# A change to a kernel

A Trainium2 kernel in raw Bass. Each change is traced through the code before it is run; then its result is given, and at the end why.

## The inputs

From the reference program:

~~~python
kernel_name = 'mk_cond_seq_d2_seqx_r2_87fb6e'
~~~

The reference program's inputs, by name, type and shape:

~~~text
x: float32 [8, 512, 512]
cond_2048: float32 [8, 1024]
mask_BxSx1_fk1: float32 [8, 512, 1]
mask_BxS_ik0: int32 [8, 512]
L0_cond_ln_w: float32 [512]
L0_cond_ln_b: float32 [512]
L0_cond_Wq: float32 [512, 512]
L0_cond_bq: float32 [512]
L0_cond_Wk: float32 [512, 512]
L0_cond_bk: float32 [512]
L0_cond_Wv: float32 [512, 512]
L0_cond_bv: float32 [512]
L0_cond_W_emb: float32 [1024, 1024]
L0_cond_b_emb: float32 [1024]
L0_cond_ln2_w: float32 [512]
L0_cond_ln2_b: float32 [512]
L0_cond_W_out: float32 [512, 512]
L0_cond_b_out: float32 [512]
L1_cond_norm_scale: float32 [512]
L1_cond_norm_bias: float32 [512]
L1_cond_Wq: float32 [512, 512]
L1_cond_bq: float32 [512]
L1_cond_Wk: float32 [512, 512]
L1_cond_bk: float32 [512]
L1_cond_Wv: float32 [512, 512]
L1_cond_bv: float32 [512]
L1_cond_film_emb_W: float32 [1024, 1024]
L1_cond_film_emb_b: float32 [1024]
L1_cond_film_norm_scale: float32 [512]
L1_cond_film_norm_bias: float32 [512]
L1_cond_film_out_W: float32 [512, 512]
L1_cond_film_out_b: float32 [512]
~~~

## The kernel

This version passes the check below. Parts that the changes do not touch are left out, as marked.

~~~python
from contextlib import ExitStack
import concourse.bass as bass
from concourse import mybir
P = 128
LAYERS = 2
B, S, D, E = 8, 512, 512, 1024
T = S // P
C = D // P
KE = E // P
UNITS = LAYERS * B
LAST = UNITS - 1
HEADS = (8, 16)
EPS = 1e-5
RING = 6
HALF = P // 2
UP = 2.0**13
# ... lines 17 to 22 left out
EXP_BITS = 0x7F800000
# ... lines 24 to 26 left out
I32 = mybir.dt.int32
# ... lines 28 to 30 left out
LN_W, LN_B, B_K, LN2_W, LN2_B, B_EMB = 0, 4, 8, 12, 16, 20
COLS = 28
V_BOUND, FILM = 4, 5
XR = 4
K_, V_, Q_, O_ = range(4)
PREPARED = ((K_, Q_, V_, O_), (K_, V_, Q_, O_))
# ... lines 37 to 40 left out
def tiles_of(name, unit, which=range(4)):
# ... lines 42 to 55 left out
def bank_of(name, i, unit):
    if name in "VQ":
        name = "first" if (name == "V") != (unit in Q_FIRST) else "second"
    elif name == "O" and unit >= LAST - 1:
# ... lines 60 to 70 left out
        for before in reversed(PLACES[:here]):
# ... lines 72 to 76 left out
def build(nc, x_d, emb_d, mask0_d, mask1_d, w_d, bias_d, wemb_d, cols_d, ident_d, blocks_d, out_d):
    with ExitStack() as ctx:
        def sb(name, shape, dt):
            return ctx.enter_context(nc.sbuf_tensor("sb_" + name, shape, dt))
        def sem(name):
            return ctx.enter_context(nc.semaphore(name))
# ... lines 83 to 109 left out
        cols = sb("cols", [P, LAYERS, COLS], F32)
# ... lines 111 to 124 left out
        ln_up = sb("ln_up", [P, LAYERS, 4, C], F32)
        peak_all = sb("peak_all", [P, LAYERS, 8], F32)
        scale_up = sb("scale_up", [P, LAYERS, 8], F32)
        scale_down = sb("scale_down", [P, LAYERS, 8], F32)
# ... lines 129 to 166 left out
        def y_at(t):
            at = t % 2 * C * HALF
            return ring_banks[:, BANKS["Y"][t // 2 * 2]:BANKS["Y"][t // 2 * 2] + 2, at:at + C * HALF]
# ... lines 170 to 193 left out
        film_part = [slice(c * 32, c * 32 + 32) for c in range(C)]
# ... lines 195 to 202 left out
        def xu(u):
            at = u % XR * T
            return x[:, at:at + T, :]
        def xt(u, t):
            return x[:, u % XR * T + t, :]
        w_hi = ([w[:] for w in w_hi0], [w_hi1[:, m] for m in range(3)] + [w_hi0[K_][:]])
        w_lo = ([w[:] for w in w_lo0], [w_lo1[:, m] for m in range(3)] + [w_lo0[K_][:]])
# ... lines 210 to 215 left out
        def sum_at(n):
            return film_ps[:, 2 * P + n:2 * P + n + 1]
        def tanh_at(unit, t):
            return tanh[:, t % 2, :] if unit == LAST else (att_ps[:].rearrange("p c n -> p (c n)"), film_ps[:])[t % 2]
        shift_ps = {(0, K_): ring[4], (0, Q_): ring[5]}
        def shift_at(layer, m):
            return shift_ps.get((layer, m), att_ps[:].rearrange("p c n -> p (c n)"))
        def shift_rows(layer, m):
            if layer == 0:
                return tanh[:, 0] if m == V_ else rows_now[:, int(m == Q_)]
            return rows_now[:, 0]
        x0_loaded = [sem(f"x0_loaded{t}") for t in range(T)]
        x_loaded = [sem(f"x_loaded{i}") for i in range(XR)]
        emb_loaded, cols_loaded, ident_loaded, blocks_loaded = sem("emb_loaded"), sem("cols_loaded"), sem("ident_loaded"), sem("blocks_loaded")
        v_column_loaded, mask_stored = sem("v_column_loaded"), sem("mask_stored")
        row_bias_loaded = [sem(f"row_bias_loaded{i}") for i in range(LAYERS)]
        wk_loaded = [sem(f"wk_loaded{c}") for c in range(C)]
        w_loaded = [sem(f"w_loaded{i}") for i in range(4)]
        film_w_loaded = [[sem(f"film_w_loaded{i}{j}") for j in range(2)] for i in range(LAYERS)]
        film_stored, rows_loaded = sem("film_stored"), sem("rows_loaded")
        first_rows_spread, first_rows_ready, v_bias_up = sem("first_rows_spread"), sem("first_rows_ready"), sem("v_bias_up")
        mask_loaded, mask_rows_loaded, out_stored = sem("mask_loaded"), sem("mask_rows_loaded"), sem("out_stored")
        mask0_loaded, mask0_ready, mask1_rows_loaded = sem("mask0_loaded"), sem("mask0_ready"), sem("mask1_rows_loaded")
        done = {name: sem("pe_" + name) for name in ("K", "V", "Q", "O", "Y")}
# ... lines 240 to 246 stand in the diff
        mask_ready, mask_scale_ready, mask_cols_ready = sem("mask_ready"), sem("mask_scale_ready"), sem("mask_cols_ready")
        v_masked, v_hi_ready, v_lo_ready = sem("v_masked"), sem("v_hi_ready"), sem("v_lo_ready")
        v_full = sem("v_full")
        last_v_low, v_bias_loaded = sem("last_v_low"), sem("v_bias_loaded")
        late_qt_hi, late_qt_lo = sem("late_qt_hi"), sem("late_qt_lo")
        turn_allowed = sem("turn_allowed")
        k_hi_ready, k_lo_ready, q_hi_ready, q_lo_ready = sem("k_hi_ready"), sem("k_lo_ready"), sem("q_hi_ready"), sem("q_lo_ready")
        kt_hi_ready, kt_lo_ready, qt_hi_ready, qt_lo_ready = (
            sem("kt_hi_ready"), sem("kt_lo_ready"), sem("qt_hi_ready"), sem("qt_lo_ready"))
        k_top_ready, k_shift_ready, k_exp, k_sum_scaled, k_recip_ready = (
            sem("k_top_ready"), sem("k_shift_ready"), sem("k_exp"), sem("k_sum_scaled"), sem("k_recip_ready"))
        q_max_ready, q_centred, q_exp, q_summed, q_sum_scaled, q_recip_ready = (
            sem("q_max_ready"), sem("q_centred"), sem("q_exp"), sem("q_summed"), sem("q_sum_scaled"), sem("q_recip_ready"))
        x_stats_ready, x_mv_ready, x_var_ready, x_rstd_ready, x_affine_ready = (
            sem("x_stats_ready"), sem("x_mv_ready"), sem("x_var_ready"), sem("x_rstd_ready"), sem("x_affine_ready"))
        x_summed, x_minus_ready, x_squared = sem("x_summed"), sem("x_minus_ready"), sem("x_squared")
        xh_ready, xp_hi_ready, xp_lo_ready = sem("xh_ready"), sem("xp_hi_ready"), sem("xp_lo_ready")
        x0_hi_ready, x0_lo_ready, xt_hi_ready, xt_lo_ready = sem("x0_hi_ready"), sem("x0_lo_ready"), sem("xt_hi_ready"), sem("xt_lo_ready")
        y_stats_ready, y_mv_ready, y_var_ready, y_rstd_ready = (
            sem("y_stats_ready"), sem("y_mv_ready"), sem("y_var_ready"), sem("y_rstd_ready"))
        y_scaled, z_ready, tanh_ready, h_ready = sem("y_scaled"), sem("z_ready"), sem("tanh_ready"), sem("h_ready")
        h_hi_ready, h_lo_ready, ht_hi_ready, ht_lo_ready = sem("h_hi_ready"), sem("h_lo_ready"), sem("ht_hi_ready"), sem("ht_lo_ready")
        x_biased, o_scaled, x_added = sem("x_biased"), sem("o_scaled"), sem("x_added")
        w_peak, w_scale_ready, w_scaled, w_hi_ready = sem("w_peak"), sem("w_scale_ready"), sem("w_scaled"), sem("w_hi_ready")
# ... lines 271 to 273 left out
        consts_ready, emb_tanh_ready, emb_ready = sem("consts_ready"), sem("emb_tanh_ready"), sem("emb_ready")
        dve_chain = sem("dve_chain")
        def prepared(layer, m):
            return 4 * layer + PREPARED[layer].index(m) + 1
# ... lines 278 to 287 left out
        def _(sp):
# ... lines 289 to 294 left out
            def load_w(layer, m):
# ... lines 296 to 301 left out
                if (layer, m) == (0, K_):
                    for c in range(C):
                        sp.dma_start(stages[0][K_][:, c, :], w_d[0][K_][c * P:c * P + P, :]).then_inc(wk_loaded[c], 16)
# ... lines 305 to 319 left out
            def store_table(layer):
                sp.wait_ge(film_ready, layer + 1)
# ... lines 322 to 325 left out
            def turn(out, source, ready, value, turned):
                sp.wait_ge(ready, value)
                sp.sem_inc(turn_allowed, 1)
                sp.dma_start_transpose(out, source).then_inc(turned, 16)
# ... lines 330 to 344 left out
            def turn_x(u, j):
# ... lines 346 to 349 left out
                for out, source, ready, turned in ((xt_hi, flat_x[0], xp_hi_ready, xt_hi_ready), (xt_lo, flat_x[1], xp_lo_ready, xt_lo_ready)):
                    turn(out[:, 2 * j:2 * j + 2].rearrange("p t c m -> p (t c) m"), source[:, 2 * j * D:2 * (j + 1) * D],
# ... lines 352 to 371 left out
            def step(u):
# ... lines 373 to 378 left out
                elif u < LAST - 1:
# ... lines 380 to 385 left out
                if u == PREP - 1:
                    sp.wait_ge(o0_ready, 1)
                    load_w(1, K_)
                elif u == PREP:
                    sp.wait_ge(film_half, 4)
                    load_w(1, V_)
                elif u == PREP + 2:
                    sp.wait_ge(w_ready[1], 1)
                    load_w(1, Q_)
                elif u == PREP + 3:
# ... lines 396 to 412 left out
            load_w(0, K_)
            load_w(0, Q_)
            sp.dma_start(mask_add[:, 0, :], mask0_d[0:1, :].broadcast_to([P, S])).then_inc(mask0_loaded, 16)
            load_w(0, V_)
# ... lines 417 to 427 left out
            for u in range(1, UNITS):
                step(u)
# ... lines 430 to 436 left out
        def _(pe):
            def take_bank(name, i, unit):
# ... lines 439 to 443 left out
                elif unit == 0 and name == "K":
                    pe.wait_ge(x0_lo_ready, i + 1)
                elif unit == 0 and name == "Q":
                    pe.wait_ge(shift_folded, folded(0, (K_, Q_)[i]))
                return bank(name, i, unit)
            def product(out, pairs, at=()):
                for n, (lhs, rhs) in enumerate(pairs):
                    for place, other in at:
# ... lines 452 to 457 left out
            def first_keys():
                hi, lo = w_hi[0][K_], w_lo[0][K_]
# ... lines 460 to 469 left out
                sum_w(0, Q_)
# ... lines 471 to 474 left out
                for i in range(C):
# ... lines 476 to 480 left out
                    if i == 1:
                        shift_sums(0, K_)
                shift_sums(0, Q_)
                shift_parts(0, V_)
                sum_w(0, V_)
            def project_keys(u, tiles=range(C), between=lambda i: None):
                hi, lo = w_hi[layer_of(u)][K_], w_lo[layer_of(u)][K_]
                for i in tiles:
                    f = slice(i * P, i * P + P)
# ... lines 490 to 493 left out
            def keys_of_first_half(u, i):
                hi, lo = w_hi[layer_of(u)][K_], w_lo[layer_of(u)][K_]
# ... lines 496 to 498 left out
                f = slice(i * P, i * P + P)
# ... lines 500 to 502 left out
            def keys_by_halves(u):
                hi, lo = w_hi[layer_of(u)][K_], w_lo[layer_of(u)][K_]
# ... lines 505 to 509 left out
                for i in range(2):
                    f = slice(i * P, i * P + P)
# ... lines 512 to 515 left out
                for i in range(2):
                    f = slice(i * P, i * P + P)
# ... lines 518 to 520 left out
            def project_tokens(name, unit, m, a_hi, a_lo, tiles=range(T), between=lambda i: None, at=()):
                hi, lo = w_hi[layer_of(unit)][m], w_lo[layer_of(unit)][m]
                for i in tiles:
                    out = take_bank(name, i, unit)
                    product(out, split_pairs(lambda c: a_hi[:, i, c, :], lambda c: a_lo[:, i, c, :],
                                             lambda c: hi[:, c, :], lambda c: lo[:, c, :]), at).then_inc(done[name], 1)
                    between(i)
            def output(unit, tiles=range(T), between=lambda i: None, at=()):
                project_tokens("O", unit, O_, ht_hi, ht_lo, tiles, between, at)
            def ln2_in_rows():
                pe.wait_ge(cols_loaded, 16)
                for layer in range(LAYERS):
                    for n, at in enumerate((LN2_W, LN2_B)):
                        for c in range(C):
                            column = cols[:, layer, at + c:at + c + 1].broadcast_to([P, 32])
# ... lines 536 to 538 left out
            def film_product(layer, half):
# ... lines 540 to 545 left out
                for c in range(C):
                    at = B_EMB + C * half + c
                    nc.tensor.matmul(out[film_part[c], :], cols[:, layer, at:at + 1].broadcast_to([P, 32]), ident[:], start=True, stop=False)
# ... lines 549 to 553 left out
            def bound_film(layer):
                pe.wait_ge(film_peak, layer + 1)
                nc.tensor.matmul(sum_at(FILM), ones[:], peak[:, layer, FILM:FILM + 1], start=True, stop=True).then_inc(film_bounded, 1)
            def first_rows():
                pe.wait_ge(film_ready, 1)
                pe.wait_ge(v_biased, 4)
                for c in range(C):
                    at = c % 2 * 2 * P
                    last = nc.tensor.matmul(ring[4 + c // 2][:, at:at + 2 * P], ident[:, 32 * c:32 * c + 1].broadcast_to([P, P]),
                                            film[:].rearrange("p n e -> p (n e)"), start=True, stop=True)
                last.then_inc(first_rows_spread, 1)
            def sum_w(layer, m):
                pe.wait_ge(w_peak, prepared(layer, m))
                if prepared(layer, m) > 1:
                    pe.wait_ge(w_scale_ready, prepared(layer, m) - 1)
                if m == V_:
                    nc.tensor.matmul(sum_at(V_BOUND), ones[:], peak[:, layer, V_BOUND:V_BOUND + 1], start=True, stop=True)
                nc.tensor.matmul(sum_at(m), ones[:], peak[:, layer, m:m + 1], start=True, stop=True).then_inc(w_summed, 1)
            def shift_parts(layer, m):
                if m != K_:
                    pe.wait_ge(w_loaded[m], 16 * (layer + 1))
                elif layer:
                    pe.wait_ge(w_loaded[K_], 16)
# ... lines 577 to 580 left out
                for c in range(C):
                    if (layer, m) == (0, K_):
                        pe.wait_ge(wk_loaded[c], 16)
                    column = cols[:, layer, LN_B + c:LN_B + c + 1].broadcast_to([P, 32])
                    last = nc.tensor.matmul(out[c * 32:c * 32 + 32, :], column, stages[layer][m][:, c, :], start=True, stop=True)
                last.then_inc(shift_part, 1)
            def shift_sums(layer, m):
                pe.wait_ge(shift_copied, folded(layer, m))
                out, rows = shift_at(layer, m), shift_rows(layer, m)
                if (layer, m) in ((0, K_), (1, K_), (1, V_)):
# ... lines 591 to 595 left out
            def pairs_of_heads(c, pairs):
                for n, (lhs, rhs) in enumerate(pairs):
                    for j in range(2):
                        g = slice(j * HALF, j * HALF + HALF)
                        last = nc.tensor.matmul(att_ps[g, c, g], lhs[:, g], rhs[:, g], start=(n == 0), stop=(n == len(pairs) - 1))
                return last
            def attention(u):
# ... lines 603 to 607 left out
                for c in range(C):
                    f = slice(c * P, c * P + P)
# ... lines 610 to 614 left out
            def first_attention():
                pe.wait_ge(kt_hi_ready, 16)
                pe.wait_ge(kt_lo_ready, 16)
                for tiles in (range(T - 1), (T - 1,)):
# ... lines 619 to 622 left out
                    for c in range(C):
                        f = slice(c * P, c * P + P)
                        for t in tiles:
                            pairs = ((tile(kt_hi, c, t), v_hi[:, t, f]), (tile(kt_hi, c, t), v_lo[:, t, f]), (tile(kt_lo, c, t), v_hi[:, t, f]))
                            for n, (lhs, rhs) in enumerate(pairs):
                                for j in range(2):
                                    g = slice(j * HALF, j * HALF + HALF)
# ... lines 630 to 632 left out
            def attend(u):
                pe.wait_ge(qt_hi_ready, 16 * (u + 1))
                if u not in Q_FIRST:
                    pe.wait_ge(att_lo_ready, att_count(u))
                for pair in ((0, 1), (2, 3)):
                    take_bank("Y", pair[0], u)
                    if u == LAST and pair[0] == 2:
                        pe.wait_ge(late_qt_hi, 16)
                    if u == 0 and pair[0] == 2:
                        pe.wait_ge(first_rows_ready, C)
                    for t in pair:
                        for c in range(C):
                            if u in Q_FIRST and t == 0:
                                pe.wait_ge(att_lo_ready, (att_count(u - 1) if u else 0) + c + 1)
                            for n, part in enumerate((att_hi, att_lo)):
                                for j in range(2):
                                    g = slice(j * HALF, j * HALF + HALF)
                                    nc.tensor.matmul(y_at(t)[:, j, c * HALF:c * HALF + HALF], tile(qt_hi, t, c)[g, :], part[g, c, g],
                                                     start=(t % 2 == c == n == 0), stop=False)
                    if pair[0] == 0:
                        pe.wait_ge(qt_lo_ready, 16 * (u + 1))
                    elif u == LAST:
                        pe.wait_ge(late_qt_lo, 16)
                    for t in pair:
                        for c in range(C):
                            for j in range(2):
                                g = slice(j * HALF, j * HALF + HALF)
                                last = nc.tensor.matmul(y_at(t)[:, j, c * HALF:c * HALF + HALF], tile(qt_lo, t, c)[g, :], att_hi[g, c, g],
                                                        start=False, stop=(t == pair[1] and c == C - 1))
                        last.then_inc(done["Y"], 1)
            def first_unit():
                def with_q(i):
                    if i == 1:
                        shift_sums(0, V_)
                        pe.wait_ge(w_scale_ready, prepared(0, V_))
# ... lines 668 to 673 left out
                project_tokens("V", 0, V_, xt_hi, xt_lo)
# ... lines 675 to 679 left out
                sum_w(0, O_)
                attend(0)
            def step(u):
                shifted = PREPARED[1][u - PREP] if PREP <= u < PREP + 3 else None
                def with_q(i):
                    if u == 1 and i >= 2:
                        film_product(1, i - 2)
                    if shifted is not None and i == 0:
                        pe.wait_ge(h_ready, 4 * u)
                        shift_parts(1, shifted)
                    elif shifted is not None and i == 2:
                        shift_sums(1, shifted)
                def with_o(i):
                    if u == 1 and i == 3:
                        bound_film(1)
                    if PREP <= u < PREP + 4 and i == 3:
                        sum_w(1, PREPARED[1][u - PREP])
# ... lines 697 to 702 left out
                project_tokens("V", u, V_, xt_hi, xt_lo)
                if u == B:
                    pe.wait_ge(w_ready[1], 3)
                project_tokens("Q", u, Q_, xt_hi, xt_lo, between=with_q)
                if shifted is not None:
                    pe.wait_ge(shift_folded, folded(1, shifted))
                pe.wait_ge(h_ready, 4 * u)
                attention(u)
                if u == 1:
                    pe.wait_ge(o0_ready, 1)
                if u == B + 1:
                    pe.wait_ge(w_ready[1], 4)
                pe.wait_ge(ht_hi_ready, 16 * u)
                pe.wait_ge(ht_lo_ready, 16 * u)
                output(u - 1, between=with_o)
                attend(u)
            def last_unit(u):
                keys_by_halves(u)
                project_keys(u, (2, 3))
                project_tokens("Q", u, Q_, xt_hi, xt_lo)
                project_tokens("V", u, V_, xt_hi, xt_lo)
                pe.wait_ge(ht_hi_ready, 16 * u)
                pe.wait_ge(ht_lo_ready, 16 * u)
# ... lines 726 to 733 stand in the diff
                out = (att_ps[:].rearrange("p c n -> p (c n)"), film_ps[:])[t % 2]
                if t < 2:
                    pe.wait_ge(att_ready, att_count(LAST))
                    pe.wait_ge(h_ready, 4 * LAST)
                else:
                    pe.wait_ge(h_lo_ready, 4 * LAST + t - 1)
                pe.wait_ge(h_ready, 4 * LAST + t + 1)
                for c in range(C):
                    last = nc.tensor.transpose(out[:, c * P:c * P + P], kt_or_y[:, t, c * P:c * P + P], ident[:])
                last.then_inc(h_turned, 1)
            def last_output(t, at=()):
                pe.wait_ge(h_hi_ready, 4 * LAST + t + 1)
                pe.wait_ge(h_lo_ready, 4 * LAST + t + 1)
                output(LAST, (t,), at=at)
            pe.wait_ge(ident_loaded, 16)
            pe.wait_ge(mask_rows_loaded, 16)
            nc.tensor.transpose(att_ps[:, 0, 0:B * T], mask_rows[0], ident[0:B * T, 0:B * T]).then_inc(mask_turned, 1)
# ... lines 751 to 763 stand in the diff
            for u in range(1, LAST):
                step(u)
            last_unit(LAST)
            last_output(0, ((6, lambda: turn_h(1)),))
            last_output(1, ((7, lambda: turn_h(2)),))
            last_output(2, ((7, lambda: turn_h(3)),))
            last_output(3)
        @block.vector
        def _(dve):
            links = [0]
            def link(ins):
                links[0] += 1
                ins.then_inc(dve_chain, 1)
                dve.wait_ge(dve_chain, links[0])
# ... lines 778 to 787 stand in the diff
                rows = row_peak[:, layer, m, :]
                if (layer, m) != (0, K_):
                    if m == K_:
                        dve.wait_ge(w_loaded[m], 16)
                    else:
                        dve.wait_ge(w_loaded[m], (64 if m == O_ else 16) * (layer + 1))
                    link(nc.vector.tensor_reduce(rows, stages[layer][m][:], AX_X, ALU.max, apply_absolute_value=True))
                if (layer, m) == (0, V_):
                    link(nc.vector.tensor_tensor(bias_rows[:], rows, ln_bias_abs[:], ALU.mult))
                    link(nc.vector.tensor_reduce(bias_row_sum[:], bias_rows[:], AX_X, ALU.add))
                if m != O_:
                    link(nc.vector.tensor_tensor(rows, rows, ln_abs[:, layer, :], ALU.mult))
                link(nc.vector.tensor_reduce(at, rows, AX_X, ALU.max))
                if m == V_:
                    bound = peak[:, layer, V_BOUND:V_BOUND + 1]
                    link(nc.vector.tensor_reduce(bound, rows, AX_X, ALU.add))
                    if layer == 0:
                        link(nc.vector.tensor_scalar(bound, bound, NORM_MAX, bias_row_sum[:], ALU.mult, ALU.add))
                    else:
                        link(nc.vector.tensor_scalar(bound, bound, NORM_MAX, None, ALU.mult))
                        top = film_tops[:, 0:1]
                        link(nc.vector.tensor_reduce(top, v_column[:], AX_X, ALU.max, apply_absolute_value=True))
                        link(nc.vector.tensor_tensor(bound, bound, top, ALU.add))
                nc.vector.tensor_scalar(at, at, TINY, None, ALU.max).then_inc(w_peak, 1)
            def first_row_peak(c):
                dve.wait_ge(wk_loaded[c], 16)
# ... lines 814 to 838 stand in the diff
            def fold(layer, m):
                dve.wait_ge(shift_summed, folded(layer, m))
                columns = shift_at(layer, m)[:, 0:C]
                if m == K_:
                    bias, shift = cols[:, layer, B_K:B_K + C], columns
                elif layer and m == V_:
                    dve.wait_ge(v_column_loaded, 16)
                    bias, shift = v_column[:], columns
                else:
                    dve.wait_ge(row_bias_loaded[layer], 32)
                    bias, shift = (bias_q[layer] if m == Q_ else bias_v)[:], shift_at(layer, m)
                if (layer, m) == (0, V_):
                    dve.wait_ge(v_bias_up, 1)
                    nc.vector.scalar_tensor_tensor(out=bias, in0=shift, scalar=scale_up[:, 0, V_BOUND:V_BOUND + 1], in1=bias, op0=ALU.mult,
                                                   op1=ALU.add).then_inc(shift_folded, 1)
                    dve.wait_ge(shift_folded, folded(0, V_))
                    return
                nc.vector.tensor_tensor(bias, shift, bias, ALU.add).then_inc(shift_folded, 1)
                dve.wait_ge(shift_folded, folded(layer, m))
# ... lines 858 to 864 stand in the diff
                link(nc.vector.tensor_scalar(v_column_up[:], v_column[:], up, ONE, ALU.mult, ALU.mult))
            def first_x_low(t):
                dve.wait_ge(x0_hi_ready, t + 1)
                nc.vector.tensor_tensor(xt_lo[:, t], ring[t].rearrange("p (c m) -> p c m", c=C), xt_hi[:, t], ALU.subtract
                                        ).then_inc(x0_lo_ready, 1)
            def split_low(m):
                for c in range(C):
                    dve.wait_ge(w_hi_ready, 4 * prepared(0, m) - C + c + 1)
                    nc.vector.scalar_tensor_tensor(out=w_lo[0][m][:, c, :], in0=stages[0][m][:, c, :], scalar=ln_up[:, 0, m, c:c + 1],
                                                   in1=w_hi[0][m][:, c, :], op0=ALU.mult, op1=ALU.subtract).then_inc(w_ready[0], 1)
            def rows_of_film(layer):
                dve.wait_ge(film_half, 2 * layer + 2)
                dve.wait_ge(ln2_ready, 1)
                if layer:
                    dve.wait_ge(film_stored, 64)
                for n in range(2):
                    link(nc.vector.scalar_tensor_tensor(out=film[:, n, :], in0=film_at(0), scalar=1.0, in1=ln2_rows[:, layer, n, :],
                                                        op0=ALU.add, op1=ALU.mult))
                link(nc.vector.tensor_tensor(film[:, 1, :], film_at(1), film[:, 1, :], ALU.add))
            def find_film_peak(layer):
                link(nc.vector.tensor_reduce(film_tops[:], film[:], AX_X, ALU.max, apply_absolute_value=True))
                at = peak[:, layer, FILM:FILM + 1]
                link(nc.vector.scalar_tensor_tensor(out=at, in0=film_tops[:, 0:1], scalar=NORM_MAX, in1=film_tops[:, 1:2],
                                                    op0=ALU.mult, op1=ALU.add))
# ... lines 889 to 897 stand in the diff
            def output_scale(layer):
                link(nc.vector.tensor_tensor(down_o[:, layer:layer + 1], scale_down[:, layer, O_:O_ + 1],
                                             scale_down[:, layer, FILM:FILM + 1], ALU.mult))
            def x_statistics(pair):
                lo, hi = 2 * pair, 2 * pair + 2
                for t in range(lo, hi):
                    dve.wait_ge(x0_loaded[t], 16)
                    nc.vector.bn_stats(x_stats[:, t, :], xt(0, t)).then_inc(x_stats_ready, 1)
                wait_here(x_stats_ready, hi, 4)
                for t in range(lo, hi):
                    nc.vector.bn_aggr(x_mean_var[:, t, :], x_stats[:, t, :]).then_inc(x_mv_ready, 1)
                dve.wait_ge(x_mv_ready, hi)
                nc.vector.tensor_scalar(x_var[:, lo:hi], x_mean_var[:, lo:hi, 1], EPS, X_UP**-2, ALU.add, ALU.mult).then_inc(x_var_ready, 1)
            def x_affine(pair):
                lo, hi = 2 * pair, 2 * pair + 2
                dve.wait_ge(x_rstd_ready, pair + 1)
                nc.vector.scalar_tensor_tensor(out=x_add[:, lo:hi], in0=x_mean_var[:, lo:hi, 0], scalar=-1.0, in1=x_rstd[:, lo:hi],
                                               op0=ALU.mult, op1=ALU.mult).then_inc(x_affine_ready, 1)
            def masked_keys(u, i):
                if u:
                    dve.wait_ge(mask_loaded, 16 * u)
                else:
                    dve.wait_ge(mask0_ready, 1)
                wait_here(done["K"], 4 * u + i + 1, i)
                nc.vector.tensor_tensor_reduce(k_or_qt[:, i, :], bank("K", i, u), mask_add[:, u % 2, :], scale_down[:, layer_of(u), K_:K_ + 1],
                                               -3.4e38, ALU.add, ALU.max, k_max[:, i:i + 1]).then_inc(k_masked, 1)
            def key_shift(u):
                bias_k = cols[:, layer_of(u), B_K:B_K + C]
# ... lines 926 to 941 left out
            def values(u, t):
                layer = layer_of(u)
                dve.wait_ge(done["V"], 4 * u + t + 1)
                down = scale_down[:, layer, V_:V_ + 1]
# ... lines 946 to 963 left out
            def queries(u, t):
# ... lines 965 to 967 left out
                nc.vector.scalar_tensor_tensor(out=here, in0=here, scalar=scale_down[:, layer, Q_:Q_ + 1],
# ... lines 969 to 990 left out
            def query_sums(u, tiles=range(T)):
                layer, heads = layer_of(u), HEADS[layer_of(u)]
                for t in tiles:
                    dve.wait_ge(q_exp, 4 * u + t + 1)
                    nc.vector.tensor_reduce(q_sum[:, t, 0:heads], by_head(q[:, t, :], u), AX_X, ALU.add).then_inc(q_summed, 1)
# ... lines 996 to 1006 left out
            def residual(unit, t):
                layer = layer_of(unit)
                dve.wait_ge(x_biased, 4 * (unit + 1))
                dve.wait_ge(done["O"], 4 * unit + t + 1)
                nc.vector.scalar_tensor_tensor(out=xt(unit, t), in0=bank("O", t, unit), scalar=down_o[:, layer:layer + 1],
                                               in1=xt(unit, t), op0=ALU.mult, op1=ALU.add).then_inc(x_new, 1)
# ... lines 1013 to 1076 left out
            def first_unit():
                find_peak(0, Q_)
                dve.wait_ge(emb_loaded, 16)
                link(nc.vector.tensor_scalar(emb_half, emb, 0.5, None, ALU.mult))
# ... lines 1081 to 1084 left out
                link(nc.vector.tensor_reduce(v_bound[:, 0:1], bias_v[:], AX_X, ALU.max, apply_absolute_value=True))
                find_scale(0, Q_)
                split_low(K_)
                find_peak(0, V_)
                fold(0, K_)
                masked_keys(0, 0)
                masked_keys(0, 1)
                masked_keys(0, 2)
                masked_keys(0, 3)
                key_shift(0)
                fold(0, Q_)
                find_scale(0, V_)
                key_sums(0)
                queries(0, 0)
                split_low(V_)
                for i in range(C):
                    low_keys(0, i)
                fold(0, V_)
                queries(0, 1)
                queries(0, 2)
                values(0, 0)
                queries(0, 3)
                values(0, 1)
                rows_of_film(0)
                find_film_peak(0)
                values(0, 2)
                find_peak(0, O_)
# ... lines 1112 to 1120 stand in the diff
                    output_scale(0)
                attended_all(0, scales_of_output)
            def second_keys_beside_h():
                masked_keys(1, 0)
                masked_keys(1, 1)
                affine(0, 0)
                masked_keys(1, 2)
                masked_keys(1, 3)
                key_shift(1)
                for t in range(1, T):
                    affine(0, t)
                gate(0, 0)
                key_sums(1)
                gate(0, 1)
                values(1, 0)
                values(1, 1)
                for i in range(C):
                    low_keys(1, i)
                gate(0, 2)
                gate(0, 3)
            def step(u):
                prepares = PREPARED[1][u - PREP] if PREP <= u < PREP + 4 else None
                if u == 1:
                    second_keys_beside_h()
# ... lines 1145 to 1153 left out
                query_sums(u)
                query_recip(u)
                for t in range(T):
                    residual(u - 1, t)
                    if u == 1 and t == 1:
                        rows_of_film(1)
                        find_film_peak(1)
                    elif prepares is not None and t == 1:
                        find_peak(1, prepares)
                if prepares is not None:
                    find_scale(1, prepares)
                attended_all(u)
                if prepares == O_:
                    output_scale(1)
                    v_scales(1)
                if u == 1:
                    film_scales(1)
            def last_unit(u):
                keys_beside_h(u)
                for t in range(T):
                    queries(u, t)
                values(u, 2)
                values(u, 3)
                query_sums(u)
# ... lines 1178 to 1184 stand in the diff
                nc.vector.memset(spare[:, 6:7], 0.0).then_inc(h_up_ready, 1)
            def last_h_low(t):
                dve.wait_ge(h_hi_ready, 4 * LAST + t + 1)
                nc.vector.scalar_tensor_tensor(out=ht_lo[:, t], in0=turned_h(t), scalar=h_up[:], in1=ht_hi[:, t], op0=ALU.mult,
                                               op1=ALU.subtract).then_inc(h_lo_ready, 1)
            def tail():
                for t in range(T):
                    attended(LAST, t)
                    y_statistics(LAST, t)
                    y_moments(LAST, (t,))
# ... lines 1195 to 1200 stand in the diff
                residual(LAST, 3)
            nc.vector.memset(minus_half[:], -0.5).then_inc(consts_ready, 1)
            nc.vector.memset(ones[:], 1.0).then_inc(consts_ready, 1)
            link(nc.vector.memset(ln_one[:], LN_ONE))
            link(nc.vector.memset(emb_wide[:], 0.0))
            x_statistics(0)
            dve.wait_ge(cols_loaded, 16)
            for layer in range(LAYERS):
                link(nc.vector.tensor_reduce(ln_abs[:, layer, :], cols[:, layer, LN_W:LN_W + C].unsqueeze(2), AX_X, ALU.max,
                                             apply_absolute_value=True))
            link(nc.vector.tensor_reduce(ln_bias_abs[:], cols[:, 0, LN_B:LN_B + C].unsqueeze(2), AX_X, ALU.max, apply_absolute_value=True))
            x_affine(0)
            x_statistics(1)
            first_row_peak(0)
            x_affine(1)
            for c in range(1, C):
                first_row_peak(c)
            find_peak(0, K_)
            dve.wait_ge(mask_turned, 1)
            nc.vector.tensor_copy(mask_cols[:], att_ps[:, 0, 0:B * T]).then_inc(mask_cols_ready, 1)
            first_x_low(0)
            find_scale(0, K_)
            for t in range(1, T):
                first_x_low(t)
            first_unit()
            for u in range(1, LAST):
                step(u)
# ... lines 1228 to 1230 left out
        def _(act):
            def scale_of(layer, m, c):
                return scale_up[:, layer, m:m + 1] if m == O_ else ln_up[:, layer, m, c:c + 1]
            def split_high(m):
                act.wait_ge(w_scale_ready, prepared(0, m))
                for c in range(C):
                    nc.scalar.activation(w_hi[0][m][:, c, :], stages[0][m][:, c, :], ACT.Copy, scale=scale_of(0, m, c)).then_inc(w_hi_ready, 1)
            def scale_and_split(layer, m):
                act.wait_ge(w_scale_ready, prepared(layer, m))
# ... lines 1240 to 1243 left out
                n = 0 if (layer, m) == (0, Q_) else 4 * (prepared(layer, m) - 3)
# ... lines 1245 to 1308 left out
            def tanh_of(unit, t):
# ... lines 1310 to 1313 left out
                elif t == 0:
                    act.wait_ge(att_ready, att_count(unit))
                elif unit == 0 or PREP <= unit < PREP + 4:
                    act.wait_ge(w_scale_ready, 4 + (unit - PREP + 1 if unit else 0))
                elif unit == 1:
                    act.wait_ge(film_ready, 2)
                nc.scalar.activation(tanh_at(unit, t), y_of(unit)[:, t, :], ACT.Tanh, scale=scale_down[:, layer, FILM:FILM + 1]
# ... lines 1321 to 1326 left out
            def high_h(unit, t):
# ... lines 1328 to 1330 left out
                elif t == 0:
                    act.wait_ge(x_squared, 8)
                nc.scalar.copy(hp_hi[:, t, :], y_of(unit)[:, t, :]).then_inc(h_hi_ready, 1)
            def high_values(u, tiles):
# ... lines 1335 to 1340 left out
                for t in tiles:
                    if u == LAST and t < 2:
                        act.wait_ge(done["V"], 4 * u + t + 1)
                        nc.scalar.activation(v_of(u)[:, t, :], bank("V", t, u), ACT.Copy, scale=scale_down[:, layer, V_:V_ + 1]
# ... lines 1345 to 1347 left out
                    elif layer:
                        act.wait_ge(done["V"], 4 * u + t + 1)
                        nc.scalar.activation(v_hi[:, t, :], bank("V", t, u), ACT.Copy, scale=scale_down[:, layer, V_:V_ + 1]
# ... lines 1351 to 1360 left out
            def exponent_of_queries(u, t):
# ... lines 1362 to 1364 left out
                elif u:
# ... lines 1366 to 1398 left out
            def copy_first_rows():
                act.wait_ge(first_rows_spread, 1)
                out = rows_now[:].rearrange("p n (j c e) -> p n j c e", j=2, c=C)
                for c in range(C):
                    at = c % 2 * 2 * P
                    nc.scalar.copy(out[:, :, :, c, :], ring[4 + c // 2][:, at:at + 2 * P].rearrange("p (n j e) -> p n j e", n=2, j=2)
                                   ).then_inc(first_rows_ready, 1)
            def first_unit():
                copy_shift(0, K_)
# ... lines 1408 to 1413 left out
                copy_shift(0, V_)
                for i in range(C):
                    exponent_of_keys(0, i)
                act.wait_ge(w_scale_ready, prepared(0, V_))
                nc.scalar.activation(bias_v[:], bias_v[:], ACT.Copy, scale=scale_up[:, 0, V_BOUND:V_BOUND + 1]).then_inc(v_bias_up, 1)
                split_high(V_)
# ... lines 1420 to 1439 left out
            def step(u):
# ... lines 1441 to 1447 left out
                if prepares is not None:
# ... lines 1449 to 1454 left out
                elif u == B:
# ... lines 1456 to 1482 left out
            act.dma_start(cols[:], cols_d).then_inc(cols_loaded, 16)
            act.dma_start(mask_rows[0], mask0_d.rearrange("b (t p) -> (b t) p", p=P)).then_inc(mask_rows_loaded, 16)
            act.dma_start(emb, emb_d).then_inc(emb_loaded, 16)
            act.dma_start(mask_rows[1].bitcast(I32), mask1_d.rearrange("b (t p) -> (b t) p", p=P)).then_inc(mask1_rows_loaded, 16)
            act.wait_ge(consts_ready, 1)
# ... lines 1488 to 1496 left out
            split_high(K_)
# ... lines 1498 to 1502 left out
            for u in range(1, LAST):
                step(u)
# ... lines 1505 to 1519 left out
        def _(pool):
            def mask_terms_of(layer):
# ... lines 1522 to 1524 left out
                else:
                    pool.wait_ge(mask1_rows_loaded, 16)
                    nc.gpsimd.tensor_scalar(mask_terms[1], mask_rows[1].bitcast(I32), 1.0, MASKED_OUT, ALU.is_equal, ALU.mult
# ... lines 1528 to 1531 left out
            def first_x_power(pair):
                at = slice(2 * pair, 2 * pair + 2)
                pool.wait_ge(x_var_ready, pair + 1)
                nc.gpsimd.tensor_tensor(x_rstd[:, at], x_var[:, at], minus_half[:, at], ALU.pow).then_inc(x_rstd_ready, 1)
# ... lines 1536 to 1544 left out
            def y_power(unit, pair):
                pool.wait_ge(y_var_ready, 2 * unit + pair + 1)
                at = slice(2 * pair, 2 * pair + 2)
                nc.gpsimd.tensor_tensor(y_rstd[:, at], y_var[:, at], minus_half[:, at], ALU.pow).then_inc(y_rstd_ready, 1)
# ... lines 1549 to 1584 left out
            def low_weight(layer, m, ready):
                for c in range(C):
                    pool.wait_ge(w_hi_ready, 4 * prepared(layer, m) - C + c + 1)
                    last = nc.gpsimd.tensor_tensor(w_lo[layer][m][:, c, :], stages[layer][m][:, c, :], w_hi[layer][m][:, c, :], ALU.subtract)
                last.then_inc(ready, 1)
            def first_unit():
# ... lines 1591 to 1595 left out
                pool.wait_ge(shift_summed, folded(0, V_))
# ... lines 1597 to 1601 left out
            def step(u):
# ... lines 1603 to 1628 left out
                elif u == B:
# ... lines 1630 to 1653 left out
            pool.wait_ge(consts_ready, 1)
# ... lines 1655 to 1662 left out
            for u in range(1, LAST):
                step(u)
# ... lines 1665 to 1682 left out
def kernel(**inputs):
# ... lines 1684 to 1692 left out
    arrays = {
        "x": a["x"], "mask0": mask0, "mask1": mask1,
        "emb": np.ascontiguousarray(by_partition(a["cond_2048"], KE).transpose(0, 2, 1)),
        "cols": np.stack([np.concatenate([by_partition(a[n], a[n].size // P) for n in names], 1) for names in _COLS], 1),
# ... lines 1697 to 1706 left out
    build(nc, ap["x"], ap["emb"], ap["mask0"], ap["mask1"],
          [[ap[n] for n in names] for names in _W], [[ap[n] for n in names] for names in _ROWS],
          [ap[n] for n in _WEMB], ap["cols"], ap["ident"], ap["blocks"], out)
    r = run_bass_kernel_spmd(nc, [arrays], core_ids=[0])
    return r.results[0]["out_0"]
~~~

## The check

Each version is built for the chip and then run in the instruction-level simulator with its race detector on. The run must end, and the outputs must be finite and agree with the reference within bounds. A version can fail by a data race, a semaphore race, a deadlock, NaN or inf, wrong values, a read of memory that it has not written, or a refusal by the build. The simulator fills memory that was never written with NaN and refuses most reads of bytes that still belong to an earlier tile.

## Change 1, to the kernel above

~~~diff
--- before.py
+++ after.py
@@ -240,7 +240,7 @@
         x0_turned, h_turned, att_summed = sem("x0_turned"), sem("h_turned"), sem("att_summed")
         w_summed, mask_turned = sem("w_summed"), sem("mask_turned")
         film_half, ln2_turned, ln2_ready = sem("film_half"), sem("ln2_turned"), sem("ln2_ready")
-        film_peak, film_bounded, film_scaled, film_ready = sem("film_peak"), sem("film_bounded"), sem("film_scaled"), sem("film_ready")
+        film_peak, film_bounded, film_ready = sem("film_peak"), sem("film_bounded"), sem("film_ready")
         shift_part, shift_copied, shift_summed, shift_folded = sem("shift_part"), sem("shift_copied"), sem("shift_summed"), sem("shift_folded")
         k_masked, v_biased, q_biased, x_new, y_ready = sem("k_masked"), sem("v_biased"), sem("q_biased"), sem("x_new"), sem("y_ready")
         att_ready, att_hi_ready, att_lo_ready = sem("att_ready"), sem("att_hi_ready"), sem("att_lo_ready")
@@ -726,8 +726,7 @@
                 output(u - 1, (0,))
                 pe.wait_ge(h_ready, 4 * u)
                 attention(u)
-                output(u - 1, (1,))
-                attend(u)
+                output(u - 1, (1,), at=((8, lambda: attend(u)),))
                 output(u - 1, (2,))
                 output(u - 1, (3,), at=((4, lambda: turn_h(0)),))
             def turn_h(t):
@@ -751,13 +750,12 @@
             for t in range(T):
                 if t == 2:
                     ln2_in_rows()
-                elif t == 3:
-                    pe.wait_ge(consts_ready, 2)
-                    sum_w(0, K_)
                 pe.wait_ge(xh_ready, t + 1)
                 for c in range(C):
                     turned = nc.tensor.transpose(ring[t][:, c * P:c * P + P], k_or_qt[:, t, c * P:c * P + P], ident[:])
                 turned.then_inc(x0_turned, 1)
+            pe.wait_ge(consts_ready, 2)
+            sum_w(0, K_)
             shift_parts(0, K_)
             pe.wait_ge(mask_cols_ready, 1)
             first_unit()
@@ -778,10 +776,15 @@
             def wait_here(semaphore, value, word):
                 dve.wait_ge(semaphore, value)
                 nc.vector.memset(spare[:, word:word + 1], 0.0)
-            def power(layer, n, end=None, step=1):
+            def power(source, layer, n, end=None, step=1):
                 at = (slice(None), layer, slice(n, n + 1 if end is None else end, step))
-                link(nc.vector.tensor_scalar(scale_down[at].bitcast(I32), peak_all[at].bitcast(I32), EXP_BITS, None, ALU.bitwise_and))
-                link(nc.vector.tensor_scalar(scale_up[at].bitcast(I32), scale_down[at].bitcast(I32), EXP_BITS, None, ALU.bitwise_xor))
+                bits = source.bitcast(I32)
+                nc.vector.tensor_scalar(scale_up[at].bitcast(I32), bits, EXP_BITS, EXP_BITS, ALU.bitwise_and, ALU.bitwise_xor
+                                        ).then_inc(dve_chain, 1)
+                links[0] += 1
+                link(nc.vector.tensor_scalar(scale_down[at].bitcast(I32), bits, EXP_BITS, None, ALU.bitwise_and))
+            def power_up(layer, n, end=None, step=1):
+                at = (slice(None), layer, slice(n, n + 1 if end is None else end, step))
                 link(nc.vector.tensor_scalar(scale_up[at], scale_up[at], UP, None, ALU.mult))
             def find_peak(layer, m):
                 at = peak[:, layer, m:m + 1]
@@ -814,25 +817,31 @@
                 link(nc.vector.tensor_reduce(row_peak[:, 0, K_, c:c + 1], stages[0][K_][:, c:c + 1, :], AX_X, ALU.max, apply_absolute_value=True))
             def find_scale(layer, m):
                 dve.wait_ge(w_summed, prepared(layer, m))
-                link(nc.vector.tensor_copy(peak_all[:, layer, m:m + 1], sum_at(m)))
                 up, down = scale_up[:, layer, m:m + 1], scale_down[:, layer, m:m + 1]
+                weighted = lambda *more: nc.vector.tensor_scalar(ln_up[:, layer, m, :], cols[:, layer, LN_W:LN_W + C], up, *more
+                                                                 ).then_inc(w_scale_ready, 1)
                 if (layer, m) == (0, V_):
+                    nc.vector.tensor_copy(peak_all[:, 0, V_:V_ + 1], sum_at(V_)).then_inc(dve_chain, 1)
+                    links[0] += 1
                     link(nc.vector.tensor_scalar(peak_all[:, 0, V_BOUND:V_BOUND + 1], sum_at(V_BOUND), v_bound[:, 0:1], TINY, ALU.add, ALU.max))
-                    power(0, V_, V_BOUND + 1, V_BOUND - V_)
+                    power(peak_all[:, 0, V_:V_BOUND + 1:V_BOUND - V_], 0, V_, V_BOUND + 1, V_BOUND - V_)
+                    power_up(0, V_, V_BOUND + 1, V_BOUND - V_)
+                    weighted(None, ALU.mult)
                     v_up = scale_up[:, 0, V_BOUND:V_BOUND + 1]
-                    nc.vector.tensor_scalar(ln_up[:, 0, V_, :], cols[:, 0, LN_W:LN_W + C], up, None, ALU.mult).then_inc(w_scale_ready, 1)
                     link(nc.vector.tensor_scalar(down, down, v_up, 0.5 / UP / X_UP, ALU.mult, ALU.mult))
                     link(nc.vector.tensor_copy(y_up[:, 0:1], v_up))
                     return
                 if m == V_:
                     link(nc.vector.tensor_copy(v_bound[:, layer:layer + 1], sum_at(V_BOUND)))
-                power(layer, m)
+                power(sum_at(m), layer, m)
                 if m == O_:
+                    power_up(layer, m)
                     nc.vector.tensor_scalar(down, down, 0.5 / UP, None, ALU.mult).then_inc(w_scale_ready, 1)
                     dve.wait_ge(w_scale_ready, prepared(layer, m))
                 else:
-                    nc.vector.tensor_scalar(ln_up[:, layer, m, :], cols[:, layer, LN_W:LN_W + C], up, None, ALU.mult
-                                            ).then_inc(w_scale_ready, 1)
+                    weighted(UP, ALU.mult, ALU.mult)
+                    dve.wait_ge(w_scale_ready, prepared(layer, m))
+                    power_up(layer, m)
                     link(nc.vector.tensor_scalar(down, down, 0.5 / UP / X_UP, None, ALU.mult))
                 if (layer, m) == (0, K_):
                     nc.vector.tensor_scalar(mask_scale[:], up, X_UP * MASK_ADD, None, ALU.mult).then_inc(mask_scale_ready, 1)
@@ -858,7 +867,8 @@
             def v_scales(layer):
                 bound = peak_all[:, layer, V_BOUND:V_BOUND + 1]
                 link(nc.vector.tensor_scalar(bound, v_bound[:, layer:layer + 1], TINY, None, ALU.max))
-                power(layer, V_BOUND)
+                power(bound, layer, V_BOUND)
+                power_up(layer, V_BOUND)
                 up, down = scale_up[:, layer, V_BOUND:V_BOUND + 1], scale_down[:, layer, V_:V_ + 1]
                 link(nc.vector.tensor_scalar(down, down, up, None, ALU.mult))
                 link(nc.vector.tensor_copy(y_up[:, layer:layer + 1], up))
@@ -889,9 +899,8 @@
                 nc.vector.tensor_scalar(at, at, TINY, None, ALU.max).then_inc(film_peak, 1)
             def film_scales(layer):
                 dve.wait_ge(film_bounded, layer + 1)
-                nc.vector.tensor_copy(peak_all[:, layer, FILM:FILM + 1], sum_at(FILM)).then_inc(film_scaled, 1)
-                dve.wait_ge(film_scaled, layer + 1)
-                power(layer, FILM)
+                power(sum_at(FILM), layer, FILM)
+                power_up(layer, FILM)
                 nc.vector.tensor_scalar(film[:], film[:], scale_up[:, layer, FILM:FILM + 1], 0.5, ALU.mult, ALU.mult).then_inc(film_ready, 1)
                 down = scale_down[:, layer, FILM:FILM + 1]
                 link(nc.vector.tensor_scalar(down, down, 0.5 / UP, None, ALU.mult))
@@ -1112,9 +1121,10 @@
                 values(0, 3)
                 film_scales(0)
                 last_value_low()
+                query_sums(0, (0,))
                 dve.wait_ge(blocks_loaded, 16)
                 mask_attention(0)
-                query_sums(0)
+                query_sums(0, (1, 2, 3))
                 query_recip(0)
                 def scales_of_output():
                     find_scale(0, O_)
@@ -1178,7 +1188,6 @@
                 mask_attention(u)
                 query_recip(u)
                 residual(u - 1, 0)
-                residual(u - 1, 1)
                 down = scale_down[:, 1, FILM:FILM + 1]
                 link(nc.vector.tensor_scalar(z_down[:], down, 2.0, None, ALU.mult))
                 link(nc.vector.tensor_scalar(h_up[:], scale_up[:, 1, FILM:FILM + 1], 1.0, None, ALU.mult))
@@ -1195,6 +1204,8 @@
                     centre(LAST, t)
                     if t:
                         last_h_low(t - 1)
+                    else:
+                        residual(LAST - 1, 1)
                     affine(LAST, t)
                 last_h_low(3)
                 residual(LAST, 2)
~~~

### Trace

1. The diff in order.
- Semaphore `film_scaled` is dropped.
- PE `last_unit`: `attend(u)` now runs inside `output(u - 1, (1,))` at place 8 (O bank of tile 1 of unit 14, the Y banks, `done["Y"]`, `done["O"]`).
- PE prologue: `sum_w(0, K_)` moves behind all four transposes (`film_ps`, `w_summed`).
- DVE `power` takes a `source`, emits two bit operations with one wait, and leaves the UP factor to `power_up`.
- `find_scale`: no copy to `peak_all` except for (0, V_). In its `else` branch, `ln_up` is formed with UP as second scalar, and `power_up` follows a wait on `w_scale_ready`.
- `v_scales` and `film_scales` use the new pair of helpers.
- DVE `first_unit`: `query_sums(0)` is split around `mask_attention(0)`.
- DVE `last_unit`: `residual(u - 1, 1)` moves into `tail`, at t = 0 before `affine`.

2. `film_scaled`. Its printed uses are the declaration, the increment in `film_scales` and the wait right after; all three go. The copied `peak_all` FILM word fed only `power`, which now reads `sum_at(FILM)`. No printed line still names the semaphore.

3. Does the later `sum_w(0, K_)` close a cycle? It waits for `w_peak` 1. DVE reaches `find_peak(0, K_)` from the `wk_loaded`, `cols_loaded` and `x_rstd_ready` waits, none of which needs this matmul. DVE then waits for `mask_turned`, incremented by PE's first transpose, and for `x0_hi_ready` 1 in `first_x_low(0)`. The transposes wait for `xh_ready` 1..4, formed from x statistics, so nothing printed makes `xh_ready` 4 depend on `w_scale_ready`. The matmul stays after `ln2_in_rows` and before `shift_parts(0, K_)`. Where ACT issues the normalised x is left out, but `split_high(K_)` is printed after that prologue. No cycle is seen.

4. `power` semantics. Before: down = peak AND E, up = down XOR E, up times UP. Now: up = (bits AND E) XOR E, and down = bits AND E. With E = 0x7F800000 both words equal the earlier ones. The Trainium skill states that in raw-bit mode immediates are raw 32-bit patterns and AND/XOR are exact on the 32-bit lane. The new source for K, Q, layer-1 V, O and FILM is one fp32 PSUM word per partition; VectorE may read PSUM, and there is only one tensor input. The output is in SBUF.

5. Are the chain counts right? The first instruction increments `dve_chain`, `links` goes up by one, then `link` adds another and waits for the sum. From 10: increments to 11 and 12, wait for 12. Only both together meet it, so both `scale_up` and `scale_down` have landed. In the (0, V_) branch the copy and the bound operation write different words of `peak_all` and the one wait covers both. The slice `V_:V_BOUND + 1:V_BOUND - V_` is 1:5:3, words 1 and 4, the same as `at` for n = 1, end = 5, step = 3.

6. Values of `ln_up`. For K, Q and layer-1 V: `weighted(UP, ALU.mult, ALU.mult)` gives (w × raw up) × 2^13; before, w × (raw up × 2^13). These are powers of two, so they agree in ordinary range. The (0, V_) branch does `power_up` on both words first and passes `None, ALU.mult`, so UP is applied once.

7. Does `power_up` overwrite `scale_up` while `weighted` reads it, or while ACT reads the unscaled word? In the `else` branch `dve.wait_ge(w_scale_ready, prepared(layer, m))` stands before it, and increments come in preparation order 1..8. ACT's `scale_of` reads `scale_up` only for O_, where `power_up` is linked before the increment; other m read `ln_up`. `mask_scale` is formed after `power_up`. `v_bias_up` reads the V_BOUND word, finished before `weighted` increments. The word is safe in each printed reader.

8. PSUM: DVE reads the sum bank a little longer. Which PE or ACT write can meet the second read? The next `sum_w` waits for `w_scale_ready` prepared − 1, incremented after both reads. `tanh_of` at odd t writes `film_ps`, but unit 0 and the preparing units wait for `w_scale_ready` 4 + k and unit 1 for `film_ready` 2 before that, all after the reads. For FILM of layer 1, `sum_w(1, ·)` waits for a `w_peak` that DVE issues after `film_scales(1)`. For FILM of layer 0, `first_rows` waits for `film_ready` 1; its call site before `sum_w(0, O_)` is in left-out lines. The earlier copy needed protection from that same write, and signals downstream of `film_ready` now follow both reads. The longer read stays covered by those waits.

9. `query_sums(0, (0,))` waits for `q_exp` 1. That exponent needs `queries(0, 0)`, issued long before on DVE. Increments of `q_summed` keep the order t = 0, 1, 2, 3. Could ACT hold exponent 0 behind `mask_attention(0)`? ACT's order there is left out; the exponent's own inputs do not need the attention. No printed dependency closes a cycle.

10. `attend(15)` inside O tile 1 of unit 14. There are four c values with three split products, so 12 pairs; place 8 lies inside the group. The O group is open while Y matmuls run with `start` flags in the Y banks. The Trainium skill says a first-matmul flag clears bits of its own 2 KiB bank only, so trouble needs a shared bank. `bank_of` gives units 14 and 15 a special O placement, with details left out. `then_inc` stays on the product's last matmul, so `done["O"]` for tile 1 comes after `done["Y"]`.

11. Does DVE now wait in the wrong order? `last_unit` does `residual(14, 0)`, fed by O tile 0 before `attention(15)`. The old `residual(14, 1)` would now wait past `attend`. It has moved after `attended(15, 0)`, `y_statistics`, `y_moments` and `centre`, which need Y tile 0. Y pair (0, 1) increments during `attend`; pair (2, 3) needs `late_qt_hi` and `late_qt_lo`; then the O tile ends and `residual(14, 1)` proceeds. If `take_bank("Y", 2)` asked for tile 1's release there would be a cycle, but Y formerly followed tile 1's product, and the printed lines do not show such a sharing. SP's order of late turns against the store of unit 14 is also left out.

12. Downstream: `turn_h(0)` in O tile 3 waits for `h_ready` 61, downstream of `affine(15, 0)`, behind `residual(14, 1)`, whose O tile is already complete on PE. `last_output(0)` waits for `h_lo_ready` from `last_h_low(0)` at t = 1, after that residual too. The `x_new` order is still tile 0 then tile 1 of unit 14, then the LAST ones. The chain runs forward.

13. Weighing. Arithmetic, chain counts and operand legality close. The riskiest new access is the Y accumulation inside the open O group, with its delayed residual. `residual(LAST - 1, 1)` placed after `centre(LAST, 0)` and before `affine` keeps DVE and PE in matching order; the bank table is the open item, with a hang as the second possibility. The forecast is a pass.

Verdict before the run: it passes the check (chance of passing: 77 in 100).

### Result

The version passed the check.

## Why change 1 passed

A near version failed with a data race:

~~~text
RaceCondition: Single-core race (core 0)
READ(sb_scale_up) without proper synchronization with prior op WRITE(sb_scale_up) which is DVE instruction #85, but this READ is only synchronized with DVE instructions through #84.
Prior Instruction I-8408 : DVE TensorScalarPtr wait:S[w_scale_ready]>=3 out=[dt.float32@sb_scale_up_set+1:[[16, 128], [3, 2]]] in=[dt.float32@sb_scale_up_set+1:[[16, 128], [3, 2]], 8192] op0=AluOpType.mult reverse0=False op1=AluOpType.bypass reverse1=False apply_transpose=False is_tensor_scalar_addr=False is_scalar_tensor_tensor=False is_tensor_tensor_scan=False negate_second_output=False  update:S[dve_chain]++1
[cut]
~~~

From that version to this one:

~~~diff
--- before.py
+++ after.py
@@ -819,6 +819,6 @@
                 dve.wait_ge(w_summed, prepared(layer, m))
                 up, down = scale_up[:, layer, m:m + 1], scale_down[:, layer, m:m + 1]
-                weighted = lambda: nc.vector.tensor_scalar(ln_up[:, layer, m, :], cols[:, layer, LN_W:LN_W + C], up, UP, ALU.mult, ALU.mult
-                                                           ).then_inc(w_scale_ready, 1)
+                weighted = lambda *more: nc.vector.tensor_scalar(ln_up[:, layer, m, :], cols[:, layer, LN_W:LN_W + C], up, *more
+                                                                 ).then_inc(w_scale_ready, 1)
                 if (layer, m) == (0, V_):
                     nc.vector.tensor_copy(peak_all[:, 0, V_:V_ + 1], sum_at(V_)).then_inc(dve_chain, 1)
@@ -826,7 +826,6 @@
                     link(nc.vector.tensor_scalar(peak_all[:, 0, V_BOUND:V_BOUND + 1], sum_at(V_BOUND), v_bound[:, 0:1], TINY, ALU.add, ALU.max))
                     power(peak_all[:, 0, V_:V_BOUND + 1:V_BOUND - V_], 0, V_, V_BOUND + 1, V_BOUND - V_)
-                    weighted()
-                    dve.wait_ge(w_scale_ready, prepared(0, V_))
                     power_up(0, V_, V_BOUND + 1, V_BOUND - V_)
+                    weighted(None, ALU.mult)
                     v_up = scale_up[:, 0, V_BOUND:V_BOUND + 1]
                     link(nc.vector.tensor_scalar(down, down, v_up, 0.5 / UP / X_UP, ALU.mult, ALU.mult))
@@ -841,5 +840,5 @@
                     dve.wait_ge(w_scale_ready, prepared(layer, m))
                 else:
-                    weighted()
+                    weighted(UP, ALU.mult, ALU.mult)
                     dve.wait_ge(w_scale_ready, prepared(layer, m))
                     power_up(layer, m)
~~~

The place that could most easily break is the shared `scale_up` word V_BOUND of layer 0. ACT scales `bias_v` by `scale_up[:, 0, V_BOUND:V_BOUND + 1]` after only `act.wait_ge(w_scale_ready, prepared(0, V_))`, which is 3. In this version `power_up(0, V_, V_BOUND + 1, V_BOUND - V_)` is linked, so DVE waits for its completion, and only then does `weighted(None, ALU.mult)` increment `w_scale_ready` to 3. Whoever waits for 3 therefore gets the word already multiplied by UP.

The near version called `weighted()` and waited for 3 before `power_up`. Its message shows that write: an in-place multiply by 8192, wait `S[w_scale_ready]>=3`, elements from offset 1 with step 3 and count 2 (words 1 and 4), update `dve_chain`. The read was synchronized through DVE instruction #84 only and the write is #85. The message text shown does not name the reader; it is likely that ACT activation.

The deciding rule, from the message and the code, is that a wait covers only writes up to its increment. In the other branch `power_up` follows the increment, but the printed cross-engine readers take `ln_up`, and `mask_scale` is formed after it on DVE.

The run shows that the remaining changes hold in the simulator; a chip was not run.

The trace in hindsight. The forecast was right. Step 7 decided it: "finished before weighted increments" is exactly the order whose reverse failed in the near version, and step 6 had noted that the (0, V_) branch scales first. Steps 3, 8, 9, 10 and 11 leaned on left-out lines: ACT's order, the call site of `first_rows`, `bank_of` and the place counting in `product`. The pass settles, for the simulator, the doubt of steps 10, 11 and 13 about a hang or a shared bank around `attend(15)`, and those of steps 3, 8 and 9.

To carry over. When a multiply is moved out of a helper that publishes a scale, list every other engine's reader of that word and check that the semaphore it waits on is incremented after the final write, branch by branch.
